# A change to a kernel

A Trainium2 kernel in raw Bass. Each change is traced through the code before it is run; then its result is given, and at the end why.

## The inputs

From the reference program:

~~~python
kernel_name = 'mk_xattn_seq_d4_seqx_r2_4af5ff'
~~~

The reference program's inputs, by name, type and shape:

~~~text
x: float32 [2, 2048, 512]
ctx_2048: float32 [2, 77, 1024]
mask_S_fk1: float32 [2048]
mask_S_fk0: float32 [2048]
L0_xattn_Wq: float32 [512, 1024]
L0_xattn_Wk: float32 [1024, 1024]
L0_xattn_Wv: float32 [1024, 1024]
L0_xattn_Wo: float32 [1024, 512]
L0_xattn_bo: float32 [512]
L0_xattn_token_indices_A: int32 [2]
L0_xattn_token_indices_B: int32 [2]
L1_xattn_wq: float32 [512, 512]
L1_xattn_wk: float32 [1024, 128]
L1_xattn_wv: float32 [1024, 128]
L1_xattn_wo: float32 [512, 512]
L1_xattn_norm_w: float32 [512]
L2_xattn_Wq: float32 [512, 1024]
L2_xattn_Wk: float32 [1024, 1024]
L2_xattn_Wv: float32 [1024, 1024]
L2_xattn_Wo: float32 [1024, 512]
L2_xattn_bo: float32 [512]
L2_xattn_token_indices_A: int32 [2]
L2_xattn_token_indices_B: int32 [2]
L3_xattn_wq: float32 [512, 512]
L3_xattn_wk: float32 [1024, 128]
L3_xattn_wv: float32 [1024, 128]
L3_xattn_wo: float32 [512, 512]
L3_xattn_norm_w: float32 [512]
~~~

## The kernel

This version passes the check below. Parts that the changes do not touch are left out, as marked.

~~~python
from contextlib import ExitStack
import numpy as np
import concourse.bass as bass
from concourse import mybir
ALU = mybir.AluOpType
ACT = mybir.ActivationFunctionType
X = mybir.AxisListType.X
F32 = mybir.dt.float32
F32R = mybir.dt.float32r
I32 = mybir.dt.int32
P = 128
ROUNDS = 2
BATCH, ROWS, C = 2, 2048, 512
TOK, CTX = 77, 1024
HEADS = 16
DENSE_D, GROUP_D, KV_HEADS = 64, 32, 4
INNER = HEADS * DENSE_D
KEYS = HEADS * TOK
TILES = ROWS // P
CT, XT = C // P, CTX // P
PAIRS = INNER // P
CHUNKS = -(-KEYS // P)
# ... lines 23 to 32 left out
GROUP_SCALE = float(np.float32(1.0) / np.sqrt(GROUP_D).astype(np.float32))
S_BANKS = [(0, 6), (6, 6), (12, 4)]
T_BANKS = [(0, 4), (4, 4), (8, 2)]
def rows_of(c):
    return min(P, KEYS - c * P)
def pairs_of(c):
    return range(c * P // (2 * TOK), (c * P + rows_of(c) - 1) // (2 * TOK) + 1)
# ... lines 40 to 48 stand in the diff
    with ctx:
        def sem(name):
            return ctx.enter_context(nc.semaphore(name))
        def sb(name, shape, dt=F32, scope=ctx):
            return scope.enter_context(nc.sbuf_tensor(name, shape, dt))
        ident = sb("ident", [P, P])
# ... lines 55 to 61 stand in the diff
        x_ring = sb("x_ring", [P, TILES, C])
        wst = [sb("wst0", [P, XT, C])]
        with ExitStack() as s:
            wst.append(sb("wst1", [P, XT, C], F32, s))
        with ExitStack() as s:
            qt_hi = sb("qt_hi", [P, 2, CT, 2 * P], F32R, s)
            qt_lo = sb("qt_lo", [P, 2, CT, 2 * P], F32R, s)
        sb("wst1_place", [P, XT, C])
        small = sb("small", [P, 88])
        banks = ctx.enter_context(nc.psum_tensor("banks", [P, 8, BANK], F32))
        with ExitStack() as s:
            kt_hi = sb("kt_hi", [P, CT, KEYS], F32R, s)
            kt_lo = sb("kt_lo", [P, CT, KEYS], F32R, s)
            vt_hi = sb("vt_hi", [P, CHUNKS, C], F32R, s)
            vt_lo = sb("vt_lo", [P, CHUNKS, C], F32R, s)
        with ExitStack() as s:
            gq_hi = sb("gq_hi", [P, CT, C], F32R, s)
            gq_lo = sb("gq_lo", [P, CT, C], F32R, s)
            go_hi = sb("go_hi", [P, CT, C], F32R, s)
            go_lo = sb("go_lo", [P, CT, C], F32R, s)
# ... lines 82 to 101 stand in the diff
            pt_hi = sb("pt_hi", [P, CHUNKS, P], F32R, s)
            pt_lo = sb("pt_lo", [P, CHUNKS, P], F32R, s)
# ... lines 104 to 117 stand in the diff
            gpt_hi = sb("gpt_hi", [P, CHUNKS, 2 * P], F32R, s)
            gpt_lo = sb("gpt_lo", [P, CHUNKS, 2 * P], F32R, s)
            xn = sb("xn", [P, 2, C], F32, s)
        with ExitStack() as s:
# ... lines 122 to 128 stand in the diff
        g_sum = [small[:, 16:32], small[:, 0:16]]
        g_rcp_of = [small[:, 32:48], small[:, 56:72]]
        g_row_max = small[:, 72:88]
        ssq = small[:, 48:50]
# ... lines 133 to 135 left out
        x_mid = nc.dram_tensor("x_mid", [BATCH, TILES, P, C], F32, kind="Internal").ap()
        const_in = sem("const_in")
        passed = sem("passed")
        stage_done = sem("stage_done")
        x_there = sem("x_there")
        x_in = [sem(f"x_in{i}") for i in range(TILES)]
        x_out = [sem(f"x_out{i}") for i in range(TILES)]
        xs_ready = sem("xs_ready")
        x_updated = sem("x_updated")
        w_in = [sem("w_in0"), sem("w_in1")]
# ... lines 146 to 153 stand in the diff
        d_shifted, d_exp, d_sum, d_rcp = sem("d_shifted"), sem("d_exp"), sem("d_sum"), sem("d_rcp")
        d_probs, d_bo_added = sem("d_probs"), sem("d_bo_added")
        d_pt_raw, d_pt_hi, d_pt_lo = sem("d_pt_raw"), sem("d_pt_hi"), sem("d_pt_lo")
        d_out = sem("d_out")
        consts_raw = sem("consts_raw")
        g_proj, kv_hi, kv_lo = sem("g_proj"), sem("kv_hi"), sem("kv_lo")
        k_spread, k_built = sem("k_spread"), sem("k_built")
        v_spread, v_built = sem("v_spread"), sem("v_built")
        wq_hi, wq_lo, wo_hi, wo_lo = sem("wq_hi"), sem("wq_lo"), sem("wo_hi"), sem("wo_lo")
        exponent_set = sem("exponent_set")
        g_sq, g_var, g_rms, g_xn = sem("g_sq"), sem("g_var"), sem("g_rms"), sem("g_xn")
        g_xt_raw, g_xt_hi, g_xt_lo = sem("g_xt_raw"), sem("g_xt_hi"), sem("g_xt_lo")
        g_q, g_qt_hi, g_qt_lo = sem("g_q"), sem("g_qt_hi"), sem("g_qt_lo")
        g_scores, g_max, g_shifted, g_exp = sem("g_scores"), sem("g_max"), sem("g_shifted"), sem("g_exp")
        g_sum_done, g_rcp, g_probs = sem("g_sum_done"), sem("g_rcp"), sem("g_probs")
# ... lines 169 to 175 stand in the diff
            eng.sem_inc(passed, 1)
        def sweep(eng, first, last, loops, step):
            i = first
            for lo, hi in loops:
# ... lines 180 to 189 left out
        def there(i, d, lo=0, n=TILES):
            return not isinstance(i, int) or lo <= i + d < n
        def duo(m, d):
            return there(m, d, 0, ALL_DUOS)
        def product(pe, dst, pairs, first=True, last=True, check=True):
            n = 3 * len(pairs)
            at = 0
            for (a_hi, a_lo), (b_hi, b_lo) in pairs:
                for a, b in ((a_hi, b_hi), (a_hi, b_lo), (a_lo, b_hi)):
                    mm = pe.matmul(dst, a, b, start=first and at == 0, stop=last and at == n - 1,
# ... lines 200 to 232 stand in the diff
                    mm = pe.transpose(banks[:, 6, ct * P:(ct + 1) * P], xs[:, u % 2, ct * P:(ct + 1) * P], ident[:, :])
                mm.then_inc(d_xt_raw, 1)
# ... lines 235 to 240 stand in the diff
                            pe.wait_ge(d_pt_lo, 3 * g - 8 + k)
                        for c in range(c0, c0 + ncs):
# ... lines 243 to 250 stand in the diff
                        if there(i, -1):
                            pe.wait_ge(d_biased, 3 * g - 2 + k)
                        cols = slice(h0 * TOK, (h0 + nh) * TOK)
                        product(pe, banks[:, k, 0:nh * TOK],
                                [((xt_hi[:, u % 2, ct, :], xt_lo[:, u % 2, ct, :]), (kt_hi[:, ct, cols], kt_lo[:, ct, cols]))
                                 for ct in range(CT)]).then_inc(d_scores, 1)
# ... lines 257 to 263 stand in the diff
                            pe.wait_ge(d_pt_lo, 3 * g - 5 + c // 4)
                        r = rows_of(c)
# ... lines 266 to 282 stand in the diff
                for b in range(BATCH):
                    for kt in range(XT):
                        mm = pe.matmul(banks[0:TOK, 3 + b, 0:P], ctx_sb[:, kt, b * TOK:(b + 1) * TOK], wv[:, kt, :],
                                       start=kt == 0, stop=kt == XT - 1)
                    mm.then_inc(g_proj, 1)
# ... lines 288 to 293 left out
            def spread_v(b):
                pe.wait_ge(kv_lo, 3 * rnd + 3)
                if b == 0:
                    pe.wait_ge(k_built, KV_HEADS * rnd + 1)
                for n in range(V_LOADS):
                    bank, at = v_load(b, n)
                    if at >= V_BANKS:
# ... lines 301 to 307 stand in the diff
                d = d0 + m
                for k, (h0, nh) in enumerate(S_BANKS):
                    if side == 0 and duo(m, -1):
                        pe.wait_ge(g_shifted, 6 * d - 2 + k)
                    if side == 1:
                        pe.wait_ge(g_shifted, 6 * d + 1 + k)
                    for grp in range(h0 // 4, -(-(h0 + nh) // 4)):
                        lo, hi = max(h0, 4 * grp), min(h0 + nh, 4 * grp + 4)
                        cols = slice((lo - 4 * grp) * TOK, (hi - 4 * grp) * TOK)
                        own = slice(side * P, (side + 1) * P)
                        mm = product(pe, banks[:, k, (lo - h0) * TOK:(hi - h0) * TOK],
                                     [((qt_hi[:, u % 2, grp, own], qt_lo[:, u % 2, grp, own]),
                                       (gk[:, grp, 0, u // DUOS, cols], gk[:, grp, 1, u // DUOS, cols]))])
                    mm.then_inc(g_scores, 1)
            def turn_probs(t, side, before):
                pe.wait_ge(g_probs, t + 1)
                for k, (c0, ncs) in enumerate(T_BANKS):
                    if before:
                        pe.wait_ge(g_pt_lo, 3 * t - 2 + k)
                    for c in range(c0, c0 + ncs):
                        mm = pe.transpose(banks[0:rows_of(c), 3 + k, (c - c0) * P:(c - c0 + 1) * P],
                                          g_pr[:, side, c * P:c * P + rows_of(c)], ident[:, :])
                    mm.then_inc(g_pt_raw, 1)
            def step(m, u):
# ... lines 332 to 341 left out
                if duo(m, 1):
# ... lines 343 to 346 left out
                    for g in range(KV_HEADS):
                        if g % 2 == 0 and duo(m, -2):
                            pe.wait_ge(x_updated, a0 + 2 * m - 3 + g // 2)
                        mm = product(pe, banks[:, 6 + g // 2, g % 2 * 2 * P:(g % 2 + 1) * 2 * P],
# ... lines 351 to 358 left out
                if duo(m, -1):
                    pe.wait_ge(g_pt_lo, 6 * d)
                    for g in range(KV_HEADS):
# ... lines 362 to 366 left out
                        mm = product(pe, banks[:, 6 + g // 2, g % 2 * 2 * P:(g % 2 + 1) * 2 * P],
# ... lines 368 to 377 left out
                if duo(m, 2):
# ... lines 379 to 381 left out
                    for side in range(2):
                        for ct in range(CT):
                            mm = pe.transpose(banks[:, side, ct * P:(ct + 1) * P], xn[:, side, ct * P:(ct + 1) * P], ident[:, :])
                        mm.then_inc(g_xt_raw, 1)
                if duo(m, -1):
# ... lines 387 to 389 left out
                    for side in range(2):
                        own = slice(side * P, (side + 1) * P)
                        product(pe, banks[:, 6 + side, :], [((ot_hi[:, ct, own], ot_lo[:, ct, own]), (go_hi[:, ct, :], go_lo[:, ct, :]))
                                                            for ct in range(CT)]).then_inc(g_out, 1)
# ... lines 394 to 399 left out
        def of_round(w, rnd):
            return w[bass.ds(rnd, 1)].rearrange("r (t p) n -> p (r t) n", p=P)
        def dense_project_act(act, rnd):
            parts = [of_round(w, rnd)[:, :, q * C:(q + 1) * C] for w in (d_wk, d_wv) for q in range(2)]
            parts += [of_round(d_wq_t, rnd), of_round(d_wo, rnd)]
            act.dma_start(wst[0][:, :, :], parts[0]).then_inc(w_in[0], 16)
            act.dma_start(wst[1][:, :, :], parts[1]).then_inc(w_in[1], 16)
            for dst, src in ((tok_sb, token_c), (idx_i, d_idx[bass.ds(rnd, 1)].rearrange("r p n -> p (r n)")),
                             (m_sb[:, 0, :], mask_a), (m_sb[:, 1, :], mask_b),
                             (bo_sb, d_bo[bass.ds(rnd, 1)].rearrange("r p n -> p (r n)"))):
                act.dma_start(dst[:, :], src).then_inc(aux_in, 16)
            for n in range(4):
                for t in range(4 * n, 4 * n + 4):
                    act.wait_ge(proj_done, 16 * rnd + t + 1)
# ... lines 414 to 420 stand in the diff
                    act.wait_ge(d_scores, 3 * (g0 + i) - 3)
                act.activation(xt_hi[:, u % 2, :, :].rearrange("p t n -> p (t n)"), banks[:, 6, :],
                               ACT.Copy).then_inc(d_xt_hi, 1)
            def step(i, u):
                g = g0 + i
                if there(i, -2):
                    if there(i, -3):
                        act.wait_ge(d_out, g - 2)
# ... lines 429 to 441 stand in the diff
            full = ncs if rows_of(c0 + ncs - 1) == P else ncs - 1
            ins = act.activation(dst[:, c0:c0 + full, :], banks[:, bank, 0:full * P].rearrange("p (c n) -> p c n", n=P), ACT.Copy)
            if full < ncs:
                c, r = c0 + full, rows_of(c0 + full)
                ins = act.activation(dst[0:r, c, :], banks[0:r, bank, full * P:ncs * P], ACT.Copy)
            return ins
        def rest_of_probs(dve, k, bank, hi, lo):
            c0, ncs = T_BANKS[k]
            full = ncs if rows_of(c0 + ncs - 1) == P else ncs - 1
            at = slice(c0, c0 + full)
            ins = dve.tensor_tensor(lo[:, at, :], banks[:, bank, 0:full * P].rearrange("p (c n) -> p c n", n=P),
                                    hi[:, at, :].bitcast(F32), ALU.subtract)
            if full < ncs:
                c, r = c0 + full, rows_of(c0 + full)
                ins = dve.tensor_tensor(lo[0:r, c, :], banks[0:r, bank, full * P:ncs * P],
# ... lines 457 to 462 left out
        def group_act(act, rnd, x0):
# ... lines 464 to 471 left out
            def step(m, u):
# ... lines 473 to 504 left out
                if duo(m, 3):
                    act.wait_ge(g_rms, d + 4)
                    act.sem_inc(passed, 1)
                    for side in range(2):
                        ins = act.activation(xn[:, side, :], ring(m, u, 6 + side), ACT.Copy, scale=rms[:, side:side + 1])
# ... lines 510 to 515 left out
            act.activation(k1[:, 0, :], banks[:, 2, 0:BATCH * TOK], ACT.Copy).then_inc(kv_hi, 1)
            for b in range(BATCH):
                act.wait_ge(g_proj, 3 * rnd + b + 2)
                act.activation(v1[0:TOK, b, 0, :], banks[0:TOK, 3 + b, 0:P], ACT.Copy).then_inc(kv_hi, 1)
            step(-2, -2)
            act.activation(go_hi[:, :, :], wst[0][:, 4:8, :], ACT.Copy).then_inc(wo_hi, 1)
            sweep(act, -1, ALL_DUOS, DUO_LOOPS, step)
        BIAS_LINKS = 20
        def bias_dve(dve, rnd):
            links = 0
            def linked(ins):
                nonlocal links
                links += 1
                ins.then_inc(bias_link, 1)
                dve.wait_ge(bias_link, BIAS_LINKS * rnd + links)
            dve.wait_ge(aux_in, 80 * rnd + 80)
# ... lines 532 to 538 left out
            linked(dve.tensor_scalar(m_sb[:, :, :], m_sb[:, :, :], -1.0, 1.0, ALU.mult, ALU.add))
            def outer(dst, s, n):
                mask = m_sb[:, s, :].unsqueeze(2).broadcast_to([P, TILES, TOK])
                token = hot[:, n, :].unsqueeze(1).broadcast_to([P, TILES, TOK])
                return dve.tensor_tensor(dst[:, :, :], mask, token, ALU.mult)
            outer(bias8, 0, 0)
            linked(outer(bias_b, 1, 2))
# ... lines 546 to 580 stand in the diff
                                  xt_hi[:, u % 2, :, :].rearrange("p t n -> p (t n)").bitcast(F32), ALU.subtract).then_inc(d_xt_lo, 1)
            def step(i, u):
                g = g0 + i
                pr = probs[:, u % 2, :]
                if there(i, -3):
                    dve.wait_ge(d_out, g - 2)
                    dve.wait_ge(d_bo_added, g - 2)
                    dve.tensor_tensor(slot(i - 3), banks[:, 7, :], slot(i - 3), ALU.add).then_inc(x_updated, 1)
                if there(i, -2):
# ... lines 590 to 597 stand in the diff
                        dve.wait_ge(d_scores, 3 * g + k + 1)
                        dve.tensor_tensor(heads3(pr[:, h0 * TOK:(h0 + nh) * TOK], nh), heads3(banks[:, k, 0:nh * TOK], nh),
                                          bias.unsqueeze(1).broadcast_to([P, nh, TOK]), ALU.add).then_inc(d_biased, 1)
                if there(i, 1, 1):
                    xt_rest(i + 1, u + 1)
                if there(i, 0):
                    wide = heads3(pr, HEADS)
                    dve.wait_ge(d_biased, 3 * g + 3)
                    dve.tensor_reduce(row_max, wide, X, ALU.max).then_inc(d_max, 1)
                    dve.wait_ge(d_max, g + 1)
                    dve.tensor_tensor(wide, wide, row_max.unsqueeze(2).broadcast_to([P, HEADS, TOK]),
                                      ALU.subtract).then_inc(d_shifted, 1)
                    dve.wait_ge(d_exp, g + 1)
                    dve.tensor_reduce(row_sum, wide, X, ALU.add).then_inc(d_sum, 1)
                    dve.wait_ge(d_sum, g + 1)
                    dve.reciprocal(row_rcp, row_sum).then_inc(d_rcp, 1)
# ... lines 614 to 619 stand in the diff
            def build_v(b):
                for n in range(V_LOADS):
                    bank, at = v_load(b, n)
                    dve.wait_ge(v_spread, BATCH * V_LOADS * rnd + at + 1)
                    for c in (2 * n, 2 * n + 1):
                        r = rows_of(c)
                        rows = banks[0:r, bank, c % 2 * 2 * P:(c % 2 + 1) * 2 * P].rearrange("p (a n) -> p a n", a=2)
                        for g in range(KV_HEADS):
# ... lines 628 to 630 left out
                            ins = dve.tensor_tensor(gv[0:r, b, s0, :, :].rearrange("p a (r n) -> p a r n", r=4),
# ... lines 632 to 634 left out
                    ins.then_inc(v_built, 1)
            def shift(t, side):
                for k, (h0, nh) in enumerate(S_BANKS):
# ... lines 638 to 642 left out
                    dve.tensor_tensor(heads3(g_pr[:, side, h0 * TOK:(h0 + nh) * TOK], nh), scores,
                                      top.unsqueeze(2).broadcast_to([P, nh, TOK]), ALU.subtract).then_inc(g_shifted, 1)
# ... lines 645 to 655 left out
            def q_rest(d, u, half_of):
                dve.wait_ge(g_qt_hi, 2 * d + 3 + half_of)
                own = slice(2 * half_of, 2 * half_of + 2)
                dve.tensor_tensor(qt_lo[:, (u + 1) % 2, own, :], two_groups(banks[:, 6 + half_of, :], 2),
                                  qt_hi[:, (u + 1) % 2, own, :].bitcast(F32), ALU.subtract).then_inc(g_qt_lo, 1)
            def step(m, u):
# ... lines 662 to 676 left out
                if duo(m, -1):
                    for half_of in range(2):
                        own = slice(2 * half_of, 2 * half_of + 2)
# ... lines 680 to 690 left out
                if duo(m, -1):
                    for side in range(2):
                        dve.wait_ge(g_out, 2 * d - 1 + side)
                        own = ring(m, u, side - 2)
# ... lines 695 to 716 left out
        def group_pool(pool, rnd):
            d0 = rnd * ALL_DUOS
            def normalise(t, side):
                pool.wait_ge(g_rcp, t + 1)
                wide = heads3(g_pr[:, side, :], HEADS)
                pool.tensor_tensor(wide, wide, g_rcp_of[side].unsqueeze(2).broadcast_to([P, HEADS, TOK]),
                                   ALU.mult).then_inc(g_probs, 1)
            def step(m, u):
# ... lines 725 to 728 left out
                if duo(m, 3):
# ... lines 730 to 732 left out
                    pool.sem_inc(passed, 1)
                    pool.tensor_scalar(mean_sq, ssq, 1.0 / C, EPS, ALU.mult, ALU.add).then_inc(g_var, 1)
# ... lines 735 to 739 left out
            pool.sem_inc(passed, 1)
            pool.tensor_tensor(go_lo[:, :, :], wst[0][:, 4:8, :], go_hi[:, :, :].bitcast(F32), ALU.subtract).then_inc(wo_lo, 1)
# ... lines 742 to 744 left out
        def _(pe):
            pe.wait_ge(const_in, 16 * 5)
            with pe.Fori(0, ROUNDS) as rnd:
                for n in range(4):
                    pe.wait_ge(w_in[n % 2], 48 * rnd + 16 * (n // 2 + 1))
                    for m in range(4):
                        t = 4 * n + m
                        if t >= 8:
                            pe.wait_ge(proj_read, 16 * rnd + t - 7)
                        for kt in range(XT):
# ... lines 755 to 768 stand in the diff
            act.activation(select[:, :], select_raw[:, :], ACT.Copy)
# ... lines 770 to 831 stand in the diff
            for dst, src in ((ident[:, :], ident_c), (half[:, :], half_c), (quarter[:, :], quarter_c), (member[:, :, :], member_c)):
                sp.dma_start(dst, src).then_inc(const_in, 16)
            sp.dma_start(select_raw[:, :], select_c).then_inc(consts_raw, 16)
            sp.dma_start(spread_raw[:, :], spread_c).then_inc(consts_raw, 16)
            x_t = x.rearrange("b (t p) n -> b t p n", p=P)
            out_t = out.rearrange("b (t p) n -> b t p n", p=P)
            sp.wait_ge(w_in[0], 48)
            for i in range(TILES):
                sp.dma_start(x_ring[:, i, :], x_t[0, i]).then_inc(x_in[i], 16)
            def announce(i, s):
                sp.wait_ge(x_in[i], 16 * s + 16)
                sp.sem_inc(x_there, 1)
            for i in range(TILES - AHEAD):
                announce(i, 0)
            def stage(s, dst, src, src_ready=None):
                def load(i):
                    sp.wait_ge(x_out[i], 16 * s + 16)
                    sp.dma_start(x_ring[:, i, :], src[i]).then_inc(x_in[i], 16)
                for i in range(TILES):
                    sp.wait_ge(x_updated, TILES * s + i + 1)
                    sp.dma_start(dst[i], x_ring[:, i, :]).then_inc(x_out[i], 16)
# ... lines 853 to 862 left out
            with sp.Fori(1, ROUNDS * 2 - 1) as t:
                stage(2 * t, x_mid[0], x_mid[1])
                stage(2 * t + 1, x_mid[1], x_mid[0])
            stage(ROUNDS * 4 - 2, out_t[0], x_mid[1])
            stage(ROUNDS * 4 - 1, out_t[1], None)
            for i in range(TILES):
# ... lines 869 to 875 stand in the diff
            member[:, FIRST_SLOT[g] + n] = (c * P + rows[:, None]) // TOK == 4 * g + np.arange(4)
    return {
        "ident_c": np.eye(P, dtype=np.float32),
# ... lines 879 to 885 stand in the diff
    }
def kernel(**inputs):
    import concourse.bacc as bacc
    from concourse.bass_utils import run_bass_kernel_spmd as run
    a = {k: np.asarray(v) for k, v in inputs.items()}
    def both(name):
        return np.stack([a[f"L{n}_xattn_{name}"] for n in (0, 2)])
# ... lines 893 to 921 left out
~~~

## The check

Each version is built for the chip and then run in the instruction-level simulator with its race detector on. The run must end, and the outputs must be finite and agree with the reference within bounds. A version can fail by a data race, a semaphore race, a deadlock, NaN or inf, wrong values, a read of memory that it has not written, or a refusal by the build. The simulator fills memory that was never written with NaN and refuses most reads of bytes that still belong to an earlier tile.

## Change 1, to the kernel above

~~~diff
--- before.py
+++ after.py
@@ -40,9 +40,11 @@
 GROUP_CHUNKS = [range(g * 4 * TOK // P, ((g + 1) * 4 * TOK - 1) // P + 1) for g in range(KV_HEADS)]
 FIRST_SLOT = [sum(len(x) for x in GROUP_CHUNKS[:g]) for g in range(KV_HEADS + 1)]
 SLOTS = FIRST_SLOT[KV_HEADS]
-WINDOW = 3 * P
 def window_start(p):
     return p * 2 * TOK // P * P
+WINDOW_AT = [0]
+for _p in range(PAIRS):
+    WINDOW_AT.append(WINDOW_AT[-1] + (-(-(_p + 1) * 2 * TOK // P)) * P - window_start(_p))
 def build(nc, x, ctx_t, mask_a, mask_b, d_wq_t, d_wk, d_wv, d_wo, d_bo, d_idx,
           g_wq, g_wk, g_wv, g_wo, g_norm, ident_c, half_c, quarter_c, member_c, select_c, spread_c, token_c, out):
     ctx = ExitStack()
@@ -55,7 +57,7 @@
         half = sb("half", [P, 2])
         quarter = sb("quarter", [P, 4])
         member = sb("member", [P, SLOTS, 4])
-        select = sb("select", [TOK, KEYS], F32R)
+        select = sb("select", [TOK, TOK + P], F32R)
         spread = sb("spread", [P, KV_HEADS * P], F32R)
         norm_sb = sb("norm_sb", [P, CT])
         ctx_sb = sb("ctx_sb", [P, XT, BATCH * TOK])
@@ -82,20 +84,27 @@
             gk = sb("gk", [P, KV_HEADS, 2, BATCH, 4 * TOK], F32R, s)
             gv = sb("gv", [P, BATCH, SLOTS, 2, P], F32R, s)
         with ExitStack() as s:
-            select_raw = sb("select_raw", [TOK, KEYS], F32, s)
+            select_raw = sb("select_raw", [TOK, TOK + P], F32, s)
             spread_raw = sb("spread_raw", [P, KV_HEADS * P], F32, s)
+            tok_sb = sb("tok_sb", [P, TOK], F32, s)
+            idx_i = sb("idx_i", [P, 4], I32, s)
+            idx_f = sb("idx_f", [P, 8], F32, s)
+            hot = sb("hot", [P, 8, TOK], F32, s)
+            bias_b = sb("bias_b", [P, TILES, TOK], F32, s)
+            m_sb = sb("m_sb", [P, 2, TILES], F32, s)
         sb("tables_place", [P, 2 * CT * KEYS + 2 * CHUNKS * C])
         with ExitStack() as s:
             bias8 = sb("bias8", [P, TILES, TOK], F32, s)
             bo_sb = sb("bo_sb", [P, C], F32, s)
             k_t = sb("k_t", [P, PAIRS, BATCH * TOK], F32, s)
             v_t = sb("v_t", [P, PAIRS, BATCH * TOK], F32, s)
+            k_bd = sb("k_bd", [P, PAIRS, 2 * TOK], F32, s)
         with ExitStack() as s:
             ot_hi = sb("ot_hi", [P, CT, 2 * P], F32R, s)
             ot_lo = sb("ot_lo", [P, CT, 2 * P], F32R, s)
             g_pr = sb("g_pr", [P, 2, KEYS], F32, s)
             squares = sb("squares", [P, 2, C], mybir.dt.bfloat16, s)
-        sb("layer_place", [P, 2 * CT * 2 * P + 2 * KEYS + C + 16])
+        sb("layer_place", [P, TILES * TOK + C + 2 * PAIRS * BATCH * TOK + PAIRS * 2 * TOK])
         with ExitStack() as s:
             xt_hi = sb("xt_hi", [P, 2, CT, P], F32R, s)
             xt_lo = sb("xt_lo", [P, 2, CT, P], F32R, s)
@@ -104,14 +113,8 @@
             probs = sb("probs", [P, 2, KEYS], F32, s)
             xs = sb("xs", [P, 2, C], F32, s)
         with ExitStack() as s:
-            k_bd = sb("k_bd", [P, PAIRS, 2 * TOK], F32, s)
-            v_bd = sb("v_bd", [P, PAIRS, WINDOW], F32, s)
-            tok_sb = sb("tok_sb", [P, TOK], F32, s)
-            idx_i = sb("idx_i", [P, 4], I32, s)
-            idx_f = sb("idx_f", [P, 8], F32, s)
-            hot = sb("hot", [P, 8, TOK], F32, s)
-            bias_b = sb("bias_b", [P, TILES, TOK], F32, s)
-            m_sb = sb("m_sb", [P, 2, TILES], F32, s)
+            sb("before_probs", [P, 2 * 2 * CT * P + 2 * CHUNKS * P], F32, s)
+            v_bd = sb("v_bd", [P, WINDOW_AT[PAIRS]], F32, s)
         with ExitStack() as s:
             gxt_hi = sb("gxt_hi", [P, CT, 2 * P], F32R, s)
             gxt_lo = sb("gxt_lo", [P, CT, 2 * P], F32R, s)
@@ -122,7 +125,7 @@
             sb("gxt_place", [P, 2 * CT * 2 * P], F32, s)
             k1 = sb("k1", [P, 2, BATCH * TOK], F32R, s)
             v1 = sb("v1", [P, BATCH, 2, P], F32R, s)
-        sb("work_place", [P, 2 * CT * 2 * P + 2 * CHUNKS * 2 * P + 2 * C + 16])
+        sb("work_place", [P, 2 * CT * 2 * P + 2 * CHUNKS * 2 * P + 2 * C])
         row_max = small[:, 0:16]
         row_sum = small[:, 16:32]
         row_rcp = small[:, 32:48]
@@ -146,8 +149,9 @@
         gw_in = sem("gw_in")
         aux_in = sem("aux_in")
         proj_done, proj_read = sem("proj_done"), sem("proj_read")
-        bd_ready, zero_done = sem("bd_ready"), sem("zero_done")
-        tab_done, tab_hi, tab_lo = sem("tab_done"), sem("tab_hi"), sem("tab_lo")
+        kbd_ready, vbd_ready, zero_done = sem("kbd_ready"), sem("vbd_ready"), sem("zero_done")
+        kt_raw, kt_hi_made, kt_lo_made = sem("kt_raw"), sem("kt_hi_made"), sem("kt_lo_made")
+        vt_raw, vt_hi_made, vt_lo_made = sem("vt_raw"), sem("vt_hi_made"), sem("vt_lo_made")
         bias_link = sem("bias_link")
         d_xt_raw, d_xt_hi, d_xt_lo = sem("d_xt_raw"), sem("d_xt_hi"), sem("d_xt_lo")
         d_scores, d_biased, d_max = sem("d_scores"), sem("d_biased"), sem("d_max")
@@ -169,7 +173,7 @@
         g_pt_raw, g_pt_hi, g_pt_lo = sem("g_pt_raw"), sem("g_pt_hi"), sem("g_pt_lo")
         g_o, g_ot_hi, g_ot_lo = sem("g_o"), sem("g_ot_hi"), sem("g_ot_lo")
         g_out = sem("g_out")
-        STAGES = 6
+        STAGES = 2
         def stage_end(eng, rnd, n):
             eng.drain().then_inc(stage_done, 1)
             eng.wait_ge(stage_done, 4 * STAGES * rnd + 4 * (n + 1))
@@ -200,33 +204,33 @@
                                    skip_group_check=not check)
                     at += 1
             return mm
-        GROUPS = CT * len(S_BANKS) + CHUNKS
-        def dense_tables_pe(pe, rnd, b):
-            base = (rnd * BATCH + b) * GROUPS
-            pe.wait_ge(w_in[0], 48 * rnd + 48)
-            pe.wait_ge(bd_ready, (rnd * BATCH + b) * 9 + 1)
-            n = 0
-            for ct in range(CT):
-                for k, (h0, nh) in enumerate(S_BANKS):
-                    if n >= 8:
-                        pe.wait_ge(tab_lo, base + n - 7)
-                    for p in range(h0 // 2, (h0 + nh) // 2):
-                        at = (p - h0 // 2) * 2 * TOK
-                        mm = pe.matmul(banks[:, n % 8, at:at + 2 * TOK], wst[0][:, p, ct * P:(ct + 1) * P],
-                                       k_bd[:, p, :], start=True, stop=True)
-                    mm.then_inc(tab_done, 1)
-                    n += 1
-            pe.wait_ge(w_in[1], 48 * rnd + 48)
-            pe.wait_ge(bd_ready, (rnd * BATCH + b) * 9 + 9)
+        GROUPS = [(ct, h0, nh) for ct in range(CT) for h0, nh in S_BANKS]
+        KT_BANKS = (0, 1, 2, 6)
+        VT_BANKS = (3, 4, 5)
+        HALF = len(GROUPS) // 2
+        def key_table_pe(pe, visit, numbers):
+            for n in numbers:
+                ct, h0, nh = GROUPS[n]
+                if n >= len(KT_BANKS):
+                    pe.wait_ge(kt_lo_made, visit * len(GROUPS) + n - len(KT_BANKS) + 1)
+                for p in range(h0 // 2, (h0 + nh) // 2):
+                    at = (p - h0 // 2) * 2 * TOK
+                    mm = pe.matmul(banks[:, KT_BANKS[n % 4], at:at + 2 * TOK], wst[0][:, p, ct * P:(ct + 1) * P],
+                                   k_bd[:, p, :], start=True, stop=True)
+                mm.then_inc(kt_raw, 1)
+        def value_table_pe(pe, visit):
+            pe.wait_ge(vbd_ready, visit + 1)
             for c in range(CHUNKS):
-                pe.wait_ge(tab_lo, base + n - 7)
+                if c >= len(VT_BANKS):
+                    pe.wait_ge(vt_lo_made, visit * CHUNKS + c - len(VT_BANKS) + 1)
                 for p in pairs_of(c):
-                    at = c * P - window_start(p)
-                    mm = pe.matmul(banks[0:rows_of(c), n % 8, :], v_bd[:, p, at:at + rows_of(c)], wst[1][:, p, :],
+                    at = WINDOW_AT[p] + c * P - window_start(p)
+                    mm = pe.matmul(banks[0:rows_of(c), VT_BANKS[c % 3], :], v_bd[:, at:at + rows_of(c)], wst[1][:, p, :],
                                    start=p == pairs_of(c)[0], stop=p == pairs_of(c)[-1])
-                mm.then_inc(tab_done, 1)
-                n += 1
-        def dense_tiles_pe(pe, g0, a0):
+                mm.then_inc(vt_raw, 1)
+        def dense_pe(pe, rnd, b):
+            visit = rnd * BATCH + b
+            g0, a0 = visit * TILES, (rnd * 2 * BATCH + b) * TILES
             def turn_x(i, u):
                 pe.wait_ge(xs_ready, g0 + i + 1)
                 for ct in range(CT):
@@ -235,6 +239,8 @@
             def step(i, u):
                 g = g0 + i
                 if there(i, -2):
+                    if isinstance(i, int) and i == 2:
+                        pe.wait_ge(vt_lo_made, CHUNKS * (visit + 1))
                     pe.wait_ge(d_probs, g - 1)
                     for k, (c0, ncs) in enumerate(T_BANKS):
                         if there(i, -3):
@@ -243,8 +249,12 @@
                             mm = pe.transpose(banks[0:rows_of(c), 3 + k, (c - c0) * P:(c - c0 + 1) * P],
                                               probs[:, u % 2, c * P:c * P + rows_of(c)], ident[:, :])
                         mm.then_inc(d_pt_raw, 1)
-                if isinstance(i, int) and i == 0:
-                    turn_x(0, 0)
+                if isinstance(i, int) and i == TILES and b < BATCH - 1:
+                    pe.wait_ge(kbd_ready, visit + 2)
+                    pe.wait_ge(d_biased, 3 * (g0 + TILES))
+                    key_table_pe(pe, visit + 1, range(HALF))
+                if isinstance(i, int) and i == TILES + 1 and b < BATCH - 1:
+                    key_table_pe(pe, visit + 1, range(HALF, len(GROUPS)))
                 if there(i, 0):
                     pe.wait_ge(d_xt_lo, g + 1)
                     for k, (h0, nh) in enumerate(S_BANKS):
@@ -257,7 +267,7 @@
                 if there(i, 1, 1):
                     turn_x(i + 1, u + 1)
                 if there(i, -2):
-                    if there(i, -3):
+                    if there(i, -3) or b:
                         pe.wait_ge(x_updated, a0 + i - 2)
                     for c in range(CHUNKS):
                         if c % 4 == 0:
@@ -266,17 +276,28 @@
                         mm = product(pe, banks[:, 7, :], [((pt_hi[0:r, c, :], pt_lo[0:r, c, :]), (vt_hi[0:r, c, :], vt_lo[0:r, c, :]))],
                                      first=c == 0, last=c == CHUNKS - 1)
                     mm.then_inc(d_out, 1)
+            if b == 0:
+                pe.wait_ge(w_in[0], 48 * rnd + 48)
+                pe.wait_ge(kbd_ready, visit + 1)
+                pe.wait_ge(proj_read, 16 * rnd + 16)
+                key_table_pe(pe, visit, range(len(GROUPS)))
+            pe.wait_ge(kt_lo_made, len(GROUPS) * (visit + 1))
+            turn_x(0, 0)
+            if b == 0:
+                pe.wait_ge(w_in[1], 48 * rnd + 48)
+            value_table_pe(pe, visit)
             sweep(pe, 0, TILES + 1, [TILE_LOOP], step)
         V_BANKS = 3
         V_LOADS = CHUNKS // 2
         def v_load(b, n):
             return 3 + (b * V_LOADS + n) % V_BANKS, b * V_LOADS + n
+        def kv_weights(n):
+            return wst[0][:, 2 * n:2 * n + 2, :].rearrange("p a n -> p (a n)").rearrange("p (t n) -> p t n", t=XT)
         def group_pe(pe, rnd, a0):
             d0 = rnd * ALL_DUOS
             def project():
                 pe.wait_ge(gw_in, 80 * rnd + 80)
-                wk = wst[0][:, 0:2, :].rearrange("p a n -> p (a n)").rearrange("p (t n) -> p t n", t=XT)
-                wv = wst[0][:, 2:4, :].rearrange("p a n -> p (a n)").rearrange("p (t n) -> p t n", t=XT)
+                wk, wv = kv_weights(0), kv_weights(1)
                 for kt in range(XT):
                     mm = pe.matmul(banks[:, 2, 0:BATCH * TOK], wk[:, kt, :], ctx_sb[:, kt, :], start=kt == 0, stop=kt == XT - 1)
                 mm.then_inc(g_proj, 1)
@@ -301,7 +322,7 @@
                         pe.wait_ge(v_built, BATCH * V_LOADS * rnd + at - V_BANKS + 1)
                     for c in (2 * n, 2 * n + 1):
                         r = rows_of(c)
-                        mm = pe.matmul(banks[0:r, bank, c % 2 * 2 * P:(c % 2 + 1) * 2 * P], select[:, c * P:c * P + r],
+                        mm = pe.matmul(banks[0:r, bank, c % 2 * 2 * P:(c % 2 + 1) * 2 * P], select[:, c * P % TOK:c * P % TOK + r],
                                        v1[0:TOK, b, :, :].rearrange("p a n -> p (a n)"), start=True, stop=True)
                     mm.then_inc(v_spread, 1)
             def scores(m, u, side):
@@ -414,7 +435,15 @@
                     act.activation((k_t if t < PAIRS else v_t)[:, t % PAIRS, :], banks[:, t % 8, 0:BATCH * TOK],
                                    ACT.Copy).then_inc(proj_read, 1)
                 act.dma_start(wst[n % 2][:, :, :], parts[n + 2]).then_inc(w_in[n % 2], 16)
-        def dense_tiles_act(act, g0):
+        def key_table_act(act, visit, numbers):
+            for n in numbers:
+                ct, h0, nh = GROUPS[n]
+                act.wait_ge(kt_raw, visit * len(GROUPS) + n + 1)
+                act.activation(kt_hi[:, ct, h0 * TOK:(h0 + nh) * TOK], banks[:, KT_BANKS[n % 4], 0:nh * TOK],
+                               ACT.Copy).then_inc(kt_hi_made, 1)
+        def dense_act(act, rnd, b):
+            visit = rnd * BATCH + b
+            g0 = visit * TILES
             def xt_part(i, u):
                 act.wait_ge(d_xt_raw, g0 + i + 1)
                 if there(i, -2):
@@ -429,13 +458,22 @@
                     for k, (c0, ncs) in enumerate(T_BANKS):
                         act.wait_ge(d_pt_raw, 3 * g - 5 + k)
                         copy_probs(act, k, 3 + k, pt_hi[:, :, :]).then_inc(d_pt_hi, 1)
-                if isinstance(i, int) and i == 0:
-                    xt_part(0, 0)
+                if isinstance(i, int) and i == TILES and b < BATCH - 1:
+                    key_table_act(act, visit + 1, range(HALF))
+                if isinstance(i, int) and i == TILES + 1 and b < BATCH - 1:
+                    key_table_act(act, visit + 1, range(HALF, len(GROUPS)))
                 if there(i, 1, 1):
                     xt_part(i + 1, u + 1)
                 if there(i, 0):
                     act.wait_ge(d_shifted, g + 1)
                     act.activation(probs[:, u % 2, :], probs[:, u % 2, :], ACT.Exp, scale=DENSE_SCALE).then_inc(d_exp, 1)
+            if b == 0:
+                key_table_act(act, visit, range(len(GROUPS)))
+            xt_part(0, 0)
+            for c in range(CHUNKS):
+                r = rows_of(c)
+                act.wait_ge(vt_raw, visit * CHUNKS + c + 1)
+                act.activation(vt_hi[0:r, c, :], banks[0:r, VT_BANKS[c % 3], :], ACT.Copy).then_inc(vt_hi_made, 1)
             sweep(act, 0, TILES + 1, [TILE_LOOP], step)
         def copy_probs(act, k, bank, dst):
             c0, ncs = T_BANKS[k]
@@ -546,35 +584,33 @@
             linked(dve.tensor_tensor(bias8[:, :, :], bias8[:, :, :], bias_b[:, :, :], ALU.add))
             assert links == BIAS_LINKS
             dve.tensor_scalar(bias8[:, :, :], bias8[:, :, :], -SUPPRESS / DENSE_SCALE, None, ALU.mult)
-        def dense_tables_dve(dve, rnd, b):
-            mask = half[:, :].unsqueeze(2).broadcast_to([P, 2, TOK])
-            own = bass.ds(b * TOK, TOK)
+        def block_diagonal_k(dve, rnd, b):
             dve.tensor_tensor(k_bd[:, :, :].rearrange("p q (h k) -> p q h k", k=TOK),
-                              k_t[:, :, own].unsqueeze(2).broadcast_to([P, PAIRS, 2, TOK]),
+                              k_t[:, :, b * TOK:(b + 1) * TOK].unsqueeze(2).broadcast_to([P, PAIRS, 2, TOK]),
                               half[:, :].unsqueeze(1).unsqueeze(3).broadcast_to([P, PAIRS, 2, TOK]),
-                              ALU.mult).then_inc(bd_ready, 1)
+                              ALU.mult).then_inc(kbd_ready, 1)
+        def block_diagonal_v(dve, rnd, b):
             dve.wait_ge(zero_done, rnd * BATCH + b + 1)
             for p in range(PAIRS):
-                at = 2 * TOK * p - window_start(p)
-                dve.tensor_tensor(v_bd[:, p, at:at + 2 * TOK].rearrange("p (h k) -> p h k", k=TOK),
-                                  v_t[:, p, own].unsqueeze(1).broadcast_to([P, 2, TOK]), mask, ALU.mult).then_inc(bd_ready, 1)
-            base = (rnd * BATCH + b) * GROUPS
-            for n in range(CT * len(S_BANKS)):
-                ct, (h0, nh) = n // len(S_BANKS), S_BANKS[n % len(S_BANKS)]
+                at = WINDOW_AT[p] + 2 * TOK * p - window_start(p)
+                ins = dve.tensor_tensor(v_bd[:, at:at + 2 * TOK].rearrange("p (h k) -> p h k", k=TOK),
+                                        v_t[:, p, b * TOK:(b + 1) * TOK].unsqueeze(1).broadcast_to([P, 2, TOK]),
+                                        half[:, :].unsqueeze(2).broadcast_to([P, 2, TOK]), ALU.mult)
+            ins.then_inc(vbd_ready, 1)
+        def key_table_dve(dve, visit, numbers):
+            for n in numbers:
+                ct, h0, nh = GROUPS[n]
                 cols = slice(h0 * TOK, (h0 + nh) * TOK)
-                dve.wait_ge(tab_hi, base + n + 1)
-                dve.tensor_tensor(kt_lo[:, ct, cols], banks[:, n % 8, 0:nh * TOK], kt_hi[:, ct, cols].bitcast(F32),
-                                  ALU.subtract).then_inc(tab_lo, 1)
-            for c in range(CHUNKS):
-                n, r = CT * len(S_BANKS) + c, rows_of(c)
-                dve.wait_ge(tab_hi, base + n + 1)
-                dve.tensor_tensor(vt_lo[0:r, c, :], banks[0:r, n % 8, :], vt_hi[0:r, c, :].bitcast(F32),
-                                  ALU.subtract).then_inc(tab_lo, 1)
+                dve.wait_ge(kt_hi_made, visit * len(GROUPS) + n + 1)
+                dve.tensor_tensor(kt_lo[:, ct, cols], banks[:, KT_BANKS[n % 4], 0:nh * TOK], kt_hi[:, ct, cols].bitcast(F32),
+                                  ALU.subtract).then_inc(kt_lo_made, 1)
         def slot(i):
             return x_ring[:, i, :] if isinstance(i, int) else x_ring[:, bass.ds(i, 1), :].rearrange("p a n -> p (a n)")
         def heads3(ap, nh):
             return ap.rearrange("p (h k) -> p h k", h=nh)
-        def dense_tiles_dve(dve, g0, a0):
+        def dense_dve(dve, rnd, b):
+            visit = rnd * BATCH + b
+            g0, a0 = visit * TILES, (rnd * 2 * BATCH + b) * TILES
             def xt_rest(i, u):
                 dve.wait_ge(d_xt_hi, g0 + i + 1)
                 dve.tensor_tensor(xt_lo[:, u % 2, :, :].rearrange("p t n -> p (t n)"), banks[:, 6, :],
@@ -590,8 +626,11 @@
                     for k in range(3):
                         dve.wait_ge(d_pt_hi, 3 * g - 5 + k)
                         rest_of_probs(dve, k, 3 + k, pt_hi[:, :, :], pt_lo[:, :, :]).then_inc(d_pt_lo, 1)
-                if isinstance(i, int) and i == 0:
-                    xt_rest(0, 0)
+                if isinstance(i, int) and i == TILES and b < BATCH - 1:
+                    key_table_dve(dve, visit + 1, range(HALF))
+                if isinstance(i, int) and i == TILES + 1 and b < BATCH - 1:
+                    block_diagonal_v(dve, rnd, b + 1)
+                    key_table_dve(dve, visit + 1, range(HALF, len(GROUPS)))
                 if there(i, 0):
                     bias = bias8[:, i, :] if isinstance(i, int) else bias8[:, bass.ds(i, 1), :].rearrange("p a n -> p (a n)")
                     for k, (h0, nh) in enumerate(S_BANKS):
@@ -614,6 +653,20 @@
                     dve.wait_ge(d_rcp, g + 1)
                     dve.tensor_tensor(wide, wide, row_rcp.unsqueeze(2).broadcast_to([P, HEADS, TOK]),
                                       ALU.mult).then_inc(d_probs, 1)
+                if isinstance(i, int) and i == TILES - 2 and b < BATCH - 1:
+                    block_diagonal_k(dve, rnd, b + 1)
+            if b == 0:
+                dve.wait_ge(proj_read, 16 * rnd + PAIRS)
+                block_diagonal_k(dve, rnd, b)
+                dve.wait_ge(proj_read, 16 * rnd + 2 * PAIRS)
+                block_diagonal_v(dve, rnd, b)
+                key_table_dve(dve, visit, range(len(GROUPS)))
+            xt_rest(0, 0)
+            for c in range(CHUNKS):
+                r = rows_of(c)
+                dve.wait_ge(vt_hi_made, visit * CHUNKS + c + 1)
+                dve.tensor_tensor(vt_lo[0:r, c, :], banks[0:r, VT_BANKS[c % 3], :], vt_hi[0:r, c, :].bitcast(F32),
+                                  ALU.subtract).then_inc(vt_lo_made, 1)
             sweep(dve, 0, TILES + 2, [TILE_LOOP], step)
         def group_dve(dve, rnd):
             d0 = rnd * ALL_DUOS
@@ -755,14 +808,11 @@
                             mm = pe.matmul(banks[:, t % 8, 0:BATCH * TOK], wst[n % 2][:, kt, m * P:(m + 1) * P],
                                            ctx_sb[:, kt, :], start=kt == 0, stop=kt == XT - 1)
                         mm.then_inc(proj_done, 1)
+                for b in range(BATCH):
+                    dense_pe(pe, rnd, b)
                 stage_end(pe, rnd, 0)
-                with pe.Fori(0, BATCH) as b:
-                    dense_tables_pe(pe, rnd, b)
-                    stage_end(pe, rnd, 2 * b + 1)
-                    dense_tiles_pe(pe, (rnd * BATCH + b) * TILES, (rnd * 2 * BATCH + b) * TILES)
-                    stage_end(pe, rnd, 2 * b + 2)
                 group_pe(pe, rnd, (rnd * 2 * BATCH + BATCH) * TILES)
-                stage_end(pe, rnd, 5)
+                stage_end(pe, rnd, 1)
         @block.scalar
         def _(act):
             act.wait_ge(consts_raw, 16 * 2)
@@ -770,62 +820,51 @@
             act.activation(spread[:, :], spread_raw[:, :], ACT.Copy)
             with act.Fori(0, ROUNDS) as rnd:
                 dense_project_act(act, rnd)
+                for b in range(BATCH):
+                    dense_act(act, rnd, b)
                 stage_end(act, rnd, 0)
-                with act.Fori(0, BATCH) as b:
-                    base = (rnd * BATCH + b) * GROUPS
-                    for n in range(CT * len(S_BANKS)):
-                        ct, (h0, nh) = n // len(S_BANKS), S_BANKS[n % len(S_BANKS)]
-                        act.wait_ge(tab_done, base + n + 1)
-                        act.activation(kt_hi[:, ct, h0 * TOK:(h0 + nh) * TOK], banks[:, n % 8, 0:nh * TOK],
-                                       ACT.Copy).then_inc(tab_hi, 1)
-                    for c in range(CHUNKS):
-                        n, r = CT * len(S_BANKS) + c, rows_of(c)
-                        act.wait_ge(tab_done, base + n + 1)
-                        act.activation(vt_hi[0:r, c, :], banks[0:r, n % 8, :], ACT.Copy).then_inc(tab_hi, 1)
-                    stage_end(act, rnd, 2 * b + 1)
-                    dense_tiles_act(act, (rnd * BATCH + b) * TILES)
-                    stage_end(act, rnd, 2 * b + 2)
                 group_act(act, rnd, (rnd * 2 * BATCH + BATCH) * TILES)
-                stage_end(act, rnd, 5)
+                stage_end(act, rnd, 1)
         @block.vector
         def _(dve):
             dve.wait_ge(const_in, 16 * 5)
             with dve.Fori(0, ROUNDS) as rnd:
                 bias_dve(dve, rnd)
+                for b in range(BATCH):
+                    dense_dve(dve, rnd, b)
                 stage_end(dve, rnd, 0)
-                with dve.Fori(0, BATCH) as b:
-                    dense_tables_dve(dve, rnd, b)
-                    stage_end(dve, rnd, 2 * b + 1)
-                    dense_tiles_dve(dve, (rnd * BATCH + b) * TILES, (rnd * 2 * BATCH + b) * TILES)
-                    stage_end(dve, rnd, 2 * b + 2)
                 group_dve(dve, rnd)
-                stage_end(dve, rnd, 5)
+                stage_end(dve, rnd, 1)
         @block.gpsimd
         def _(pool):
             pool.memset(exponent, -0.5).then_inc(exponent_set, 1)
             pool.wait_ge(exponent_set, 1)
             with pool.Fori(0, ROUNDS) as rnd:
-                stage_end(pool, rnd, 0)
                 for b in range(BATCH):
-                    pool.memset(v_bd[:, :, :], 0.0).then_inc(zero_done, 1)
-                    stage_end(pool, rnd, 2 * b + 1)
-                    if b == BATCH - 1:
-                        for dst, src in ((wst[0][:, 0:2, :].rearrange("p a n -> p (a n)").rearrange("p (t n) -> p t n", t=XT), of_round(g_wk, rnd)),
-                                         (wst[0][:, 2:4, :].rearrange("p a n -> p (a n)").rearrange("p (t n) -> p t n", t=XT), of_round(g_wv, rnd)),
-                                         (wst[0][:, 4:8, :], of_round(g_wo, rnd)), (wst[1][:, 0:4, :], of_round(g_wq, rnd)),
-                                         (norm_sb[:, :], g_norm[bass.ds(rnd, 1)].rearrange("r p n -> p (r n)"))):
-                            pool.dma_start(dst, src).then_inc(gw_in, 16)
                     stage, g = rnd * 2 * BATCH + b, (rnd * BATCH + b) * TILES
+                    if b == 0:
+                        pool.memset(v_bd[:, :], 0.0).then_inc(zero_done, 1)
                     for i in range(TILES):
+                        if i == 2 and b > 0:
+                            pool.wait_ge(d_pt_raw, 3 * g)
+                            pool.sem_inc(passed, 1)
+                            pool.memset(v_bd[:, :], 0.0).then_inc(zero_done, 1)
                         pool.wait_ge(x_in[i], 16 * stage + 16)
-                        if i >= 2:
+                        if i >= 2 or b > 0:
                             pool.wait_ge(d_xt_raw, g + i - 1)
                         pool.sem_inc(passed, 1)
                         pool.tensor_copy(xs[:, i % 2, :], x_ring[:, i, :]).then_inc(xs_ready, 1)
                         pool.tensor_tensor(x_ring[:, i, :], x_ring[:, i, :], bo_sb[:, :], ALU.add).then_inc(d_bo_added, 1)
-                    stage_end(pool, rnd, 2 * b + 2)
+                        if i == 3 and b == BATCH - 1:
+                            pool.wait_ge(vt_raw, BATCH * CHUNKS * (rnd + 1))
+                            pool.sem_inc(passed, 1)
+                            for dst, src in ((kv_weights(0), of_round(g_wk, rnd)), (kv_weights(1), of_round(g_wv, rnd)),
+                                             (wst[0][:, 4:8, :], of_round(g_wo, rnd)), (wst[1][:, 0:4, :], of_round(g_wq, rnd)),
+                                             (norm_sb[:, :], g_norm[bass.ds(rnd, 1)].rearrange("r p n -> p (r n)"))):
+                                pool.dma_start(dst, src).then_inc(gw_in, 16)
+                stage_end(pool, rnd, 0)
                 group_pool(pool, rnd)
-                stage_end(pool, rnd, 5)
+                stage_end(pool, rnd, 1)
         @block.sync
         def _(sp):
             sp.dma_start(ctx_sb[:, :, :], ctx_t.rearrange("(t p) n -> p t n", p=P)).then_inc(const_in, 16)
@@ -869,7 +908,6 @@
                 sp.wait_ge(x_out[i], 16 * ROUNDS * 4)
 def constants():
     rows = np.arange(P)
-    keys = np.arange(KEYS)
     member = np.zeros((P, SLOTS, 4), np.float32)
     for g, chunks in enumerate(GROUP_CHUNKS):
         for n, c in enumerate(chunks):
@@ -879,7 +917,7 @@
         "half_c": (rows[:, None] // DENSE_D == np.arange(2)).astype(np.float32),
         "quarter_c": (rows[:, None] // GROUP_D == np.arange(4)).astype(np.float32),
         "member_c": member,
-        "select_c": (keys[None, :] % TOK == np.arange(TOK)[:, None]).astype(np.float32),
+        "select_c": (np.arange(TOK + P)[None, :] % TOK == np.arange(TOK)[:, None]).astype(np.float32),
         "spread_c": np.concatenate([(rows[:, None] == g * GROUP_D + rows[None, :] % GROUP_D).astype(np.float32)
                                     for g in range(KV_HEADS)], axis=1),
         "token_c": np.ascontiguousarray(np.broadcast_to(np.arange(TOK, dtype=np.float32), (P, TOK))),
~~~

### Trace

1. The hunks in order.
 - Constants: `WINDOW_AT` replaces the fixed window.
 - SBUF: `select`/`select_raw` shrink to [77, 205]. `tok_sb`, `idx_i`, `idx_f`, `hot`, `bias_b` and `m_sb` move to the tables region. `k_bd` moves to the layer region. `v_bd` goes on top of `probs`. Place sizes change.
 - Semaphores: `bd_ready` and `tab_*` split into `kbd_ready`, `vbd_ready`, `kt_*`, `vt_*`. `STAGES` goes 6 to 2.
 - PE, ACT, DVE: tables are built inside `dense_pe`, `dense_act`, `dense_dve`, key tables in banks 0, 1, 2, 6 and value tables in banks 3, 4, 5. The next batch's key table is built at steps 16 and 17.
 - `spread_v` indexes `select` modulo TOK.
 - Main blocks: BATCH becomes a Python loop and stage ends inside the dense part go. Pool starts its tile work with no stage end in front.
 - `constants()`: `select_c` is narrowed.

2. Window arithmetic. With 2*TOK = 154, the window widths are 256 for p=0..3, 384 for p=4 (768 is floored to 512 at its start, 770 rounds up to 896), and 256 for p=5..7. The sum is 2176 words. For p=7, `at` is WINDOW_AT[7] + 1078 - 1024 = 1920 + 54, ending at 2128 of 2176. For chunk 9 (80 rows), p=7, the columns are 1920+128 to 1920+208, inside. In bounds.

3. Overlays in words. The layer scope is 1232+512+1232+1232+1232 = 5440, equal to its place; the group scope is 2048+2464+512 = 5024. In work, `xt` and `pt` take 2048+2560 = 4608, which is `before_probs`. `v_bd` spans 4608..6784 and `probs` 4608..7072, so `v_bd` touches `probs`, not `xs`. The group scope's 2048+5120+1024 = 8192 equals the place. The bias scratch totals 2686 words, inside `kt_hi` (4928). `select` gives back over 1000 words, so the total shrinks.

4. Does `kt_hi` overwrite bias scratch still in use? `key_table_act` waits `kt_raw`, PE sends that after `kbd_ready`, and DVE sends `kbd_ready` after `bias_dve`, whose last reader of `bias_b` is `linked`. `select_raw` and `spread_raw` are read on ACT before its `proj_read` increments, which PE waits for before it sends `kt_raw`. Closed.

5. `select` columns: c*128 % 77 is at most 76, and 76+128 = 204 is within 205. The entry at column j is one where j % 77 equals the row, which reproduces (c*128 + j) % 77. The values match.

6. PSUM, first build. `key_table_pe` for b=0 waits `proj_read` 16, so all projection banks are drained. For n=4, bank 0 waits `kt_lo_made` 1. Value chunk 3 waits `vt_lo_made` 1. Step 2 waits `vt_lo_made` 10 before it transposes into banks 3..5. At i=16, PE waits `d_biased` 3*(g0+16), so banks 0..2 are free; bank 6 was released by `d_xt_lo` for tile 15. Each bank has its reader's wait.

7. `probs` against `v_bd`. For b=1, Pool clears after `d_pt_raw >= 3*g`, which is 48 in round 0: the transposes of tile 15 are done, and they are the last readers. DVE writes the diagonal after `zero_done`. The first write of `probs` in the new batch follows DVE's ten `vt_hi_made` waits, so the value matmuls have finished. Ordered both ways. Pool can reach i=2 of b=1 because its i=0 and 1 need `d_xt_raw` 15 and 16 and the `x_in` reloads of tiles 0 and 1, and step 17 on PE transposes before the second key half. No cycle there.

8. `block_diagonal_k` for batch 1 is at i=14 and needs an integer i; `TILE_LOOP` is defined in left-out lines, so this stays open. The gw loads wait `vt_raw` 20*(rnd+1), after PE's last reads of both `wst` buffers. Closed.

9. Pool's removed barrier. The old block opened with `stage_end(pool, rnd, 0)`, which needed all four engines, DVE among them after `dve.wait_ge(aux_in, 80 * rnd + 80)`. That wait covered five ACT DMAs, the last filling `bo_sb`. The new Pool block runs `memset(v_bd)`, `wait_ge(x_in[i], 16 * stage + 16)`, `tensor_copy`, then `tensor_tensor(x_ring[:, i, :], x_ring[:, i, :], bo_sb[:, :], ALU.add)`. For b=0, i=0 and i=1, `if i >= 2 or b > 0` skips `d_xt_raw`. Does anything else carry `aux_in` to Pool?

10. Round 0: `x_in[0]` comes from SP after `sp.wait_ge(w_in[0], 48)`. The third `wst[0]` load is issued by ACT after `proj_done` 12, and PE gets there through `w_in` and `proj_read`, none of which passes through DVE or waits `aux_in`. ACT issues the `bo_sb` DMA before that `wst[0]` load on the same queue; the Trainium skill's DMA page says completion is not FIFO per issuing engine, but also that each engine's semaphore increment lands after every earlier write from that engine. Both transfers have 128 partitions and so use all 16 engines: in round 0 tiles 0 and 1 read `bo_sb` after the write, behind `w_in[0]` 48 and `x_in`. From i=2, `d_xt_raw >= 1` follows `kt_lo_made`, which follows DVE's `aux_in` wait.

11. Round 1: after `stage_end(..., 0, 1)`, ACT and Pool are both released. ACT issues the `bo_sb` DMA again; Pool clears 2176 words, waits `x_in[0]` at 16*4+16 = 80, and adds. That load is SP's, driven by `x_updated` and `x_out` of earlier stages, not by ACT's round-1 issue. So Pool's read of `bo_sb` for tiles 0 and 1 is unordered with the DMA's write even if one queue counted as FIFO. The region meanwhile held `ot_hi` words from the group layer, so an early read would also give wrong numbers.

12. Weighing. The overlays, windows and table banks close on their waits. The missing edge between the `bo_sb` DMA and Pool's first two adds exists on every schedule, in round 1. In round 0 the transfer was issued much earlier, so unwritten bytes are unlikely to be what is met first. The forecast is a data race on `bo_sb` reported by the detector.

Verdict before the run: it fails with a data race (chance of passing: 6 in 100).

### Result

The version read memory that it had not written, or went out of bounds.

~~~text
RuntimeError: Attempt to read data for sbuf tensor bo_sb (id: 41) accessed memory that's potentially conflicting with
  - ot_lo (line 55, 
~~~

## Trying a fix

Steps 9 to 11 found it: Pool's first two adds lack an `aux_in` wait. `bo_sb` spans words 1232 to 1744 of the layer region, inside `ot_lo` (1024 to 2048), not `ot_hi` as step 11 says. The cut message therefore fits round 1; sensor numbers: id 41, line 55.

~~~diff
--- before.py
+++ after.py
@@ -845,4 +845,5 @@
                     if b == 0:
                         pool.memset(v_bd[:, :], 0.0).then_inc(zero_done, 1)
+                        pool.wait_ge(aux_in, 80 * rnd + 80)
                     for i in range(TILES):
                         if i == 2 and b > 0:
~~~

Five loads of 16 make 80 per round, so the wait orders the full `bo_sb` transfer before every add of both batches. ACT issues those loads without needing Pool, so no cycle arises, and the next round's increments follow the stage ends. The clearing of `v_bd` stays in front. What remains is a second fault hidden by the first, chiefly step 14 of the sweep, which rests on the left-out `TILE_LOOP`; the other printed orders close. Chance of passing: 80 in 100.

The patched version passed the check.

The run confirms that the added wait removes the refused read, and that `TILE_LOOP` hid no second fault; the patched version was not run on a chip. The patch cures the fault. Placed before the tile loop, it also holds tile 0's `tensor_copy`, which does not read `bo_sb`. The message gives no "sensor numbers": it prints id 41 for `bo_sb` and line 55 for `ot_lo`.

## Why change 1 failed

The rule that decides the case: a DMA's data may be read only behind a full completion count that shows it landed, as the Trainium skill's DMA page says. Before the change Pool had that order through the `stage_end(pool, rnd, 0)` in front of its tiles, since DVE reached its own only after its `aux_in` wait. The change moved that stage end behind the tiles.

The refusal of bytes that belong to an earlier tile is the checker's. A chip could be harmed too: stale words could be added to x (not run).

The trace in hindsight. Step 12 chose the wrong symptom. It said "unwritten bytes are unlikely to be what is met first", weighing round 0 only, and forecast the race detector's report instead of the memory check's. Step 11 already had the other half: in round 1 the region holds group-layer words. Pool's path to the add after the stage end is one memset, an `x_in` that SP raises without ACT's new loads, and one copy, against a DMA that ACT queues behind two `wst` loads and four small ones.

Step 2 gave the wrong start for p=4: 616, not 768, is floored to 512; the width 384 and the sum 2176 stand.

Steps 9 and 11 found the missing edge correctly. Step 8 left one point open on left-out lines, and the patched version passes with the same code there.

To carry over. When a stage barrier is removed, find for each DMA-filled operand the wait that the barrier carried to its reader. If the buffer overlays another and the code loops, the second trip's early read can meet the earlier tile's bytes, so forecast that refusal beside the race.
